# Start-up reordering, ones fill on GpSimd, output stores on the SP queue, and a two-deep product/result tail on VectorE

A Trainium2 kernel in raw Bass for eight cores, reviewed for correctness before it was run.

## The reference

~~~python
import numpy as np
import jax
import jax.numpy as jnp
def _softmax(x, axis=-1):
    return jax.nn.softmax(x, axis=axis)
def _gelu(x):
    return jax.nn.gelu(x, approximate=True)
def _silu(x):
    return jax.nn.silu(x)
def _sigmoid(x):
    return jax.nn.sigmoid(x)
def _layernorm(x, axis=-1, eps=1e-5):
    m = jnp.mean(x, axis=axis, keepdims=True)
    v = jnp.var(x, axis=axis, keepdims=True)
    return (x - m) / jnp.sqrt(v + eps)
def _scatter_add(tgt, idx, src, axis=0):
    return tgt.at[idx].add(src)
def _segment_sum(src, seg, n):
    return jax.ops.segment_sum(src, seg, n)
kernel_name = 'mk_recurrent_d1_jaxref_1024_2796e7'
def setup_inputs(seed: int = 0):
    np.random.seed(seed)
    _w = jnp.asarray
    def _L0_attn_setup():
        import jax, jax.numpy as jnp
        import numpy as np
        PALACE_N = 64
        PALACE_BLOCK = 8
        def _palace_base():
            pid = jnp.arange(PALACE_N) // PALACE_BLOCK
            intra = pid[:, None] == pid[None, :]
            return jnp.where(intra, 1.0, 0.5).astype(jnp.float32)
        def _get_mask(T, inter_palace_weight):
            base = _palace_base()
            ii = jnp.arange(T) % PALACE_N
            base_T = base[ii[:, None], ii[None, :]]
            intra = (base_T == 1.0).astype(jnp.float32)
            inter = (base_T < 1.0).astype(jnp.float32)
            return intra + jax.nn.sigmoid(inter_palace_weight) * inter
        key = jax.random.key(seed)
        ks = jax.random.split(key, 5)
        B, T, D = (4, 2048, 1024)
        x = jax.random.normal(ks[0], (B, T, D), dtype=jnp.float32)
        s = 1.0 / np.sqrt(D)
        Wq = jax.random.normal(ks[1], (D, D), dtype=jnp.float32) * s
        Wk = jax.random.normal(ks[2], (D, D), dtype=jnp.float32) * s
        Wv = jax.random.normal(ks[3], (D, D), dtype=jnp.float32) * s
        inter_palace_weight = jnp.float32(0.1)
        return {'x': x, 'Wq': Wq, 'Wk': Wk, 'Wv': Wv, 'inter_palace_weight': inter_palace_weight}
    _L0_attn_in = _L0_attn_setup()
    def _L0_ffn_setup():
        import jax, jax.numpy as jnp
        import numpy as np
        EPS = 1e-05
        def _quantize(W):
            gamma = jnp.mean(jnp.abs(W))
            return jnp.clip(jnp.round(W / (gamma + EPS)), -1.0, 1.0)
        key = jax.random.key(seed)
        k_x, k_w1, k_b1, k_w2, k_b2 = jax.random.split(key, 5)
        n_embd = 1024
        d_ff = 4 * n_embd
        B, S = (4, 4096)
        bound1 = 1.0 / np.sqrt(n_embd)
        bound2 = 1.0 / np.sqrt(d_ff)
        x = jax.random.normal(k_x, (B, S, n_embd), dtype=jnp.float32)
        W1 = jax.random.uniform(k_w1, (d_ff, n_embd), jnp.float32, -bound1, bound1)
        b1 = jax.random.uniform(k_b1, (d_ff,), jnp.float32, -bound1, bound1)
        W2 = jax.random.uniform(k_w2, (n_embd, d_ff), jnp.float32, -bound2, bound2)
        b2 = jax.random.uniform(k_b2, (n_embd,), jnp.float32, -bound2, bound2)
        return {'x': x, 'W1': W1, 'b1': b1, 'W2': W2, 'b2': b2}
    _L0_ffn_in = _L0_ffn_setup()
    _d = {
        "L0_attn_x": _L0_attn_in["x"],
        "L0_attn_Wq": _L0_attn_in["Wq"],
        "L0_attn_Wk": _L0_attn_in["Wk"],
        "L0_attn_Wv": _L0_attn_in["Wv"],
        "L0_attn_inter_palace_weight": _L0_attn_in["inter_palace_weight"],
        "L0_ffn_W1": _L0_ffn_in["W1"],
        "L0_ffn_b1": _L0_ffn_in["b1"],
        "L0_ffn_W2": _L0_ffn_in["W2"],
        "L0_ffn_b2": _L0_ffn_in["b2"],
    }
    _x0 = _d["L0_attn_x"]
    _d["L0_attn_x"] = jax.random.normal(jax.random.fold_in(jax.random.key(seed), 1), (8, 2048, 1024), dtype=_x0.dtype)
    del _x0
    return _d
def reference(L0_attn_x, L0_attn_Wq, L0_attn_Wk, L0_attn_Wv, L0_attn_inter_palace_weight, L0_ffn_W1, L0_ffn_b1, L0_ffn_W2, L0_ffn_b2):
    def _L0_attn_ref(x, Wq, Wk, Wv, inter_palace_weight):
        import jax, jax.numpy as jnp
        import numpy as np
        PALACE_N = 64
        PALACE_BLOCK = 8
        def _palace_base():
            pid = jnp.arange(PALACE_N) // PALACE_BLOCK
            intra = pid[:, None] == pid[None, :]
            return jnp.where(intra, 1.0, 0.5).astype(jnp.float32)
        def _get_mask(T, inter_palace_weight):
            base = _palace_base()
            ii = jnp.arange(T) % PALACE_N
            base_T = base[ii[:, None], ii[None, :]]
            intra = (base_T == 1.0).astype(jnp.float32)
            inter = (base_T < 1.0).astype(jnp.float32)
            return intra + jax.nn.sigmoid(inter_palace_weight) * inter
        B, T, D = x.shape
        H = 16
        hd = D // H
        scale = hd ** (-0.5)
        pmask = _get_mask(T, inter_palace_weight)
        q = (x @ Wq.T).reshape(B, T, H, hd)
        k = (x @ Wk.T).reshape(B, T, H, hd)
        v = (x @ Wv.T).reshape(B, T, H, hd)
        attn = jnp.einsum('bqhd,bkhd->bhqk', q, k) * scale
        attn = attn * pmask[None, None, :, :]
        attn = jax.nn.softmax(attn, axis=-1)
        attn = jnp.nan_to_num(attn, nan=0.0)
        out = jnp.einsum('bhqk,bkhd->bqhd', attn, v)
        return out.reshape(B, T, D)
    def _L0_ffn_ref(x, W1, b1, W2, b2):
        import jax, jax.numpy as jnp
        import numpy as np
        EPS = 1e-05
        def _quantize(W):
            gamma = jnp.mean(jnp.abs(W))
            return jnp.clip(jnp.round(W / (gamma + EPS)), -1.0, 1.0)
        Wq1 = _quantize(W1)
        Wq2 = _quantize(W2)
        h = jax.nn.relu(jnp.einsum('bsd,fd->bsf', x, Wq1) + b1)
        out = jnp.einsum('bsf,df->bsd', h, Wq2) + b2
        return out
    x = L0_attn_x
    xn = _layernorm(x, axis=-1)
    s = _L0_attn_ref(xn, L0_attn_Wq, L0_attn_Wk, L0_attn_Wv, L0_attn_inter_palace_weight)
    g = _silu(_L0_ffn_ref(xn, L0_ffn_W1, L0_ffn_b1, L0_ffn_W2, L0_ffn_b2))
    x = x + s * g
    return x
~~~

## The kernel before

This version passed the check below.

~~~python
import contextlib
import numpy as np
import concourse.bass as bass
import concourse.mybir as mybir
from concourse.bass_utils import run_bass_kernel_spmd
F32 = mybir.dt.float32
BF16 = mybir.dt.bfloat16
AF = mybir.ActivationFunctionType
ALU = mybir.AluOpType
AX = mybir.AxisListType
T, D, F = 2048, 1024, 4096
H, HD = 16, 64
HP = H // 2
DC = D // 128
KC = T // 128
TS = T // 512
NQ = 4
FCQ = F // NQ // 128
NITP = HP * TS
NGR = NITP * KC // 2
NGAM = F * D // (128 * 2048)
ARENA = 206816
XR = 4
PR = 4
QR = 4
SR = 3
GR = 3
ER = 8
PRE = [("K", 0, 0), ("Q", 0), ("K", 0, 1), ("K", 0, 2), ("K", 0, 3)]
FFN = []
for _q in range(NQ):
    FFN += [("F1", _q, fc, ts) for fc in range(FCQ) for ts in range(TS)]
    FFN += [("F2", _q, dc, ts) for dc in range(DC) for ts in range(TS)]
F_OF = {u: i for i, u in enumerate(FFN)}
THR_SLOT = (30, 58)
FFN_FROM = 32
def build_slots():
    slot = [None] * NGR
    for i in range(1, NITP):
        slot[8 * i - 3] = ("Q", i)
    for hp in range(1, HP):
        for ts, back in enumerate((16, 13, 10, 7)):
            slot[32 * hp - back] = ("K", hp, ts)
    for k in range(2):
        assert slot[THR_SLOT[k]] is None
        slot[THR_SLOT[k]] = ("THR", k)
    free = [g for g in range(NGR) if slot[g] is None]
    vs = [("V", tc) for tc in range(KC)]
    fs = list(FFN)
    for g in free:
        if vs:
            slot[g] = vs.pop(0)
        elif g >= FFN_FROM:
            slot[g] = fs.pop(0)
    return slot, fs
SLOT, TAIL = build_slots()
UNITS = PRE + [u for u in SLOT if u is not None] + TAIL
NPRE = len(PRE)
NATT = len(UNITS) - len(TAIL)
U_OF = {u: i for i, u in enumerate(UNITS)}
LASTF2 = [("F2", NQ - 1, dc, ts) for dc in range(DC) for ts in range(TS)]
BANK = [6 + i % 2 if i < NATT else (i - NATT) % 8 for i in range(len(UNITS))]
ON_ACT = {u for u in TAIL if u[0] == "F1"} | set(LASTF2)
EV_AT = {}
_n = [0, 0]
for _u in UNITS:
    _n[_u in ON_ACT] += 1
    EV_AT[_u] = _n[_u in ON_ACT]
GAM_AT = {}
for _i in range(NGAM):
    GAM_AT.setdefault(4 + (3 * _i) // 2, []).append(_i)
for _i in range(NGAM):
    GAM_AT.setdefault(29 + (7 * _i) // 4, []).append(NGAM + _i)
THR_EV = {THR_SLOT[0] + 1: 0, THR_SLOT[1] + 1: 1}
NQZ = len(FFN) // 4
def quant_after(f):
    return f // 4 + 2 if f % 4 == 1 and f // 4 + 2 < NQZ else None
STAGE = []
for _g in range(NGR + 1):
    STAGE += [("gam", i) for i in GAM_AT.get(_g, [])]
    if THR_EV.get(_g) == 0:
        STAGE += [("qz", 0), ("qz", 1)]
    if _g >= 1 and SLOT[_g - 1] in F_OF:
        if quant_after(F_OF[SLOT[_g - 1]]) is not None:
            STAGE.append(("qz", quant_after(F_OF[SLOT[_g - 1]])))
for _u in TAIL:
    if quant_after(F_OF[_u]) is not None:
        STAGE.append(("qz", quant_after(F_OF[_u])))
assert len(STAGE) == 2 * NGAM + NQZ
def perm_for(t):
    pid = (np.arange(t) % 64) // 8
    return np.argsort(pid, kind="stable")
def build_nc():
    nc = bass.Bass("TRN2", target_bir_lowering=False)
    xP = nc.dram_tensor("xP", [T, D], F32, kind="ExternalInput").ap()
    xT = nc.dram_tensor("xT", [D, T], F32, kind="ExternalInput").ap()
    wqd = nc.dram_tensor("wqb", [HP * 128, DC * 128], F32, kind="ExternalInput").ap()
    wkd = nc.dram_tensor("wkb", [HP * 128, DC * 128], F32, kind="ExternalInput").ap()
    wvd = nc.dram_tensor("wvb", [2 * 128, DC * 512], F32, kind="ExternalInput").ap()
    w1d = nc.dram_tensor("w1b", [F, D], F32, kind="ExternalInput").ap()
    w2d = nc.dram_tensor("w2b", [F, D], F32, kind="ExternalInput").ap()
    b1d = nc.dram_tensor("b1r", [128, F // 128], F32, kind="ExternalInput").ap()
    b2d = nc.dram_tensor("b2r", [128, DC], F32, kind="ExternalInput").ap()
    ipwd = nc.dram_tensor("ipw", [128, 1], F32, kind="ExternalInput").ap()
    idd = nc.dram_tensor("ident", [128, 128], BF16, kind="ExternalInput").ap()
    outT = nc.dram_tensor("outT", [D, T], F32, kind="ExternalOutput").ap()
    arena = nc.alloc_sbuf_tensor("arena", [128, ARENA], mybir.dt.uint8).ap()
    def at(off, cols, dtype):
        return arena[0:128, off:off + cols * (2 if dtype == BF16 else 4)].bitcast(dtype)
    vt = at(2 * T, HP * KC * 192, BF16)
    s_of = [at(0 if p == 0 else 2 * T + 2 * KC * 192 * (p - 1), T, BF16) for p in range(HP)]
    o = 2 * T + 2 * HP * KC * 192
    o_xn = o
    xn = at(o, DC * T, BF16)
    o += 2 * DC * T
    o_att = o
    qb = [at(o + 2048 * i, 1024, BF16) for i in range(2)]
    o += 4096
    kb = [at(o + 2 * T * i, T, BF16) for i in range(2)]
    o += 4 * T
    pt = [at(o + 2048 * i, 1024, BF16) for i in range(PR)]
    o += 2048 * PR
    wq = at(o, 1024, BF16)
    wk = at(o + 2048, 1024, BF16)
    o += 4096
    un = [at(o + 1024 * i, 512, BF16) for i in range(2)]
    lnd = at(o + 2048, 512, F32)
    rcp = at(o + 4096, 512, BF16)
    o += 5120
    xr = [at(o_xn + 2048 * i, 512, F32) for i in range(ER)]
    ot = [at(o_att + 2048 * i, 512, F32) for i in range(ER)]
    cb = at(o_att + 2048 * ER, 512, F32)
    gb = [at(o_att + 2048 * ER + 2048 + 1024 * i, 512, BF16) for i in range(2)]
    assert o_att + 2048 * ER + 4096 <= o
    o_y = o
    y = at(o, DC * T, BF16)
    o += 2 * DC * T
    o_h = o
    h = at(o, FCQ * T, BF16)
    o += 2 * FCQ * T
    gam = [at(o_y + 8192 * i, 2048, F32) for i in range(GR)]
    wv = [at(o_h + 20480, DC * 512, BF16), at(o_y + 8192 * GR, DC * 512, BF16)]
    xs = [at(o_h + 4096 * i, 1024, F32) for i in range(XR)]
    xh = [at(o_h + 16384 + 2048 * i, 1024, BF16) for i in range(2)]
    stg = [at(o + 4096 * i, 1024, F32) for i in range(SR)]
    o += 4096 * SR
    wz = [at(o + 2048 * i, 1024, BF16) for i in range(QR)]
    o += 2048 * QR
    lt = at(o, 1024, BF16)
    o += 2048
    ident = at(o, 128, BF16)
    o += 256
    b1r = at(o, F // 128, F32)
    o += 128
    b2r = at(o, DC, F32)
    o += 32
    gred = at(o, 2 * NGAM, F32)
    o += 128
    gsum = [at(o + 32 * i, 1, F32) for i in range(2)]
    thr = [at(o + 64 + 32 * i, 1, F32) for i in range(2)]
    thrn = [at(o + 128 + 32 * i, 1, F32) for i in range(2)]
    o += 192
    onesf = at(o, 128, F32)
    o += 512
    ipwt, sge, sgp, sig, epsT = [at(o + 32 * i, 1, F32) for i in range(5)]
    o += 160
    bst = [at(o + 64 * i, 12, F32) for i in range(2)]
    o += 128
    bmv = [at(o + 32 * i, 2, F32) for i in range(2)]
    lnv = [at(o + 64 + 32 * i, 1, F32) for i in range(2)]
    rsd = [at(o + 128 + 32 * i, 1, F32) for i in range(2)]
    o += 192
    biasm4 = at(o, 1, F32)
    o += 32
    assert o <= ARENA, o
    PS = nc.alloc_psum_tensor("PS", [128, 4096], F32).ap()
    PSh = PS.bitcast(BF16)
    def bank(i):
        return PS[:, 512 * i:512 * (i + 1)]
    def v_a(hp, kc):
        return vt[:, 192 * (hp * KC + kc):192 * (hp * KC + kc) + 128]
    def v_b(hp, kc):
        return vt[:, 192 * (hp * KC + kc) + 64:192 * (hp * KC + kc) + 192]
    def v_heads(half, kc):
        return vt.rearrange("p (h k a c) -> p h k a c", h=HP, k=KC, a=3)[:, 4 * half:4 * half + 4, kc, 0:3:2, :]
    es = contextlib.ExitStack()
    def sem(name):
        return es.enter_context(nc.semaphore(name))
    d_id, d_b1, d_b2, d_ipw = sem("d_id"), sem("d_b1"), sem("d_b2"), sem("d_ipw")
    d_x = [sem(f"d_x{i}") for i in range(XR)]
    d_wv = [sem(f"d_wv{i}") for i in range(2)]
    d_wq, d_wk = sem("d_wq"), sem("d_wk")
    d_gam = [sem(f"d_gam{i}") for i in range(GR)]
    d_stg = [sem(f"d_stg{i}") for i in range(SR)]
    d_xr = [sem(f"d_xr{i}") for i in range(ER)]
    d_out = [sem(f"d_out{i}") for i in range(ER)]
    p_tr, p_v, p_u, p_s, p_pv = sem("p_tr"), sem("p_v"), sem("p_u"), sem("p_s"), sem("p_pv")
    a_sg, a_lnv, a_rs, a_xn, a_v = sem("a_sg"), sem("a_lnv"), sem("a_rs"), sem("a_xn"), sem("a_v")
    a_exp, a_ln, a_rc, a_u = sem("a_exp"), sem("a_ln"), sem("a_rc"), sem("a_u")
    v_c, v_sg, v_st, v_mv, v_xh = sem("v_c"), sem("v_sg"), sem("v_st"), sem("v_mv"), sem("v_xh")
    v_u, v_n, v_s = sem("v_u"), sem("v_n"), sem("v_s")
    v_gam, v_gs, v_thr, v_lt, v_qz = sem("v_gam"), sem("v_gs"), sem("v_thr"), sem("v_lt"), sem("v_qz")
    v_cb, v_o = sem("v_cb"), sem("v_o")
    def wait_out_of_psum(e, units):
        on_v = [EV_AT[u] for u in units if u not in ON_ACT]
        on_a = [EV_AT[u] for u in units if u in ON_ACT]
        if on_v:
            e.wait_ge(v_u, max(on_v))
        if on_a:
            e.wait_ge(a_u, max(on_a))
    def sync_program(e):
        e.dma_start(out=xs[0][:], in_=xP[0:128, :]).then_inc(d_x[0], 16)
        e.dma_start(out=ident[:], in_=idd[:]).then_inc(d_id, 16)
        e.dma_start(out=ipwt[:], in_=ipwd[:]).then_inc(d_ipw, 16)
        e.dma_start(out=b1r[:], in_=b1d[:]).then_inc(d_b1, 16)
        e.dma_start(out=b2r[:], in_=b2d[:]).then_inc(d_b2, 16)
        for tc in range(1, KC):
            if tc >= XR:
                e.wait_ge(v_xh, tc - XR + 1)
            e.dma_start(out=xs[tc % XR][:], in_=xP[tc * 128:(tc + 1) * 128, :]).then_inc(d_x[tc % XR], 16)
        for kind, i in STAGE:
            if kind == "gam":
                src = (w1d if i < NGAM else w2d)[256 * (i % NGAM):256 * (i % NGAM + 1), :]
                if i >= GR:
                    e.wait_ge(v_gam, i - GR + 1)
                e.dma_start(out=gam[i % GR][:], in_=src.rearrange("(b p) n -> p b n", p=128)
                            ).then_inc(d_gam[i % GR], 16)
            else:
                qi, j = i // 16, i % 16
                row = (qi * 8 + j % 8) * 128
                if i >= SR:
                    e.wait_ge(v_qz, i - SR + 1)
                e.dma_start(out=stg[i % SR][:], in_=(w1d if j < 8 else w2d)[row:row + 128, :]
                            ).then_inc(d_stg[i % SR], 16)
    def gpsimd_program(e):
        e.dma_start(out=wv[0][:], in_=wvd[0:128, :]).then_inc(d_wv[0], 16)
        e.dma_start(out=wk[:], in_=wkd[0:128, :]).then_inc(d_wk, 16)
        e.dma_start(out=wq[:], in_=wqd[0:128, :]).then_inc(d_wq, 16)
        e.wait_ge(v_xh, KC - 4)
        e.dma_start(out=wv[1][:], in_=wvd[128:256, :]).then_inc(d_wv[1], 16)
        for hp in range(1, HP):
            e.wait_ge(p_u, U_OF[("K", hp - 1, TS - 1)] + 1)
            e.dma_start(out=wk[:], in_=wkd[hp * 128:(hp + 1) * 128, :]).then_inc(d_wk, 16)
            e.wait_ge(p_u, U_OF[("Q", hp * TS - 1)] + 1)
            e.dma_start(out=wq[:], in_=wqd[hp * 128:(hp + 1) * 128, :]).then_inc(d_wq, 16)
        e.wait_ge(v_s, NITP)
        e.wait_ge(p_u, U_OF[("F1", NQ - 1, FCQ - 1, TS - 1)] + 1)
        for i in range(len(LASTF2) + ER):
            if i >= ER:
                n = i - ER
                dc, ts = LASTF2[n][2], LASTF2[n][3]
                e.wait_ge(v_o, n + 1)
                e.dma_start(out=outT[dc * 128:(dc + 1) * 128, ts * 512:(ts + 1) * 512],
                            in_=ot[n % ER][:]).then_inc(d_out[n % ER], 16)
            if i < len(LASTF2):
                dc, ts = LASTF2[i][2], LASTF2[i][3]
                e.dma_start(out=xr[i % ER][:], in_=xT[dc * 128:(dc + 1) * 128, ts * 512:(ts + 1) * 512]
                            ).then_inc(d_xr[i % ER], 16)
        for i in range(ER):
            e.wait_ge(d_out[i], 16 * (len(LASTF2) // ER))
    def tensor_program(e):
        def unit(u):
            i = U_OF[u]
            out = bank(BANK[i])
            before = [j for j in range(i) if BANK[j] == BANK[i]]
            if before:
                wait_out_of_psum(e, [UNITS[before[-1]]])
            if u[0] == "K":
                hp, ts = u[1], u[2]
                if ts == 0:
                    e.wait_ge(d_wk, 16 * (hp + 1))
                for c in range(DC):
                    mm = e.matmul(out, wk[:, c * 128:(c + 1) * 128],
                                  xn[:, c * T + ts * 512:c * T + (ts + 1) * 512],
                                  start=(c == 0), stop=(c == DC - 1))
            elif u[0] == "Q":
                hp, ts = u[1] // TS, u[1] % TS
                if ts == 0:
                    e.wait_ge(d_wq, 16 * (hp + 1))
                for c in range(DC):
                    mm = e.matmul(out, wq[:, c * 128:(c + 1) * 128],
                                  xn[:, c * T + ts * 512:c * T + (ts + 1) * 512],
                                  start=(c == 0), stop=(c == DC - 1))
            elif u[0] == "V":
                tc = u[1]
                if tc == 0:
                    e.wait_ge(d_wv[1], 16)
                for c in range(DC):
                    mm = e.matmul(out, xn[:, c * T + tc * 128:c * T + (tc + 1) * 128],
                                  wv[1][:, c * 512:(c + 1) * 512],
                                  start=(c == 0), stop=(c == DC - 1))
            elif u[0] == "THR":
                e.wait_ge(v_gs, u[1] + 1)
                mm = e.matmul(out[:, 0:1], onesf[:], gsum[u[1]][:], start=True, stop=True)
            elif u[0] == "F1":
                n = F_OF[u] // 4
                ts = u[3]
                if ts == 0:
                    e.wait_ge(v_qz, n + 1)
                for c in range(DC):
                    mm = e.matmul(out, wz[n % QR][:, c * 128:(c + 1) * 128],
                                  xn[:, c * T + ts * 512:c * T + (ts + 1) * 512],
                                  start=(c == 0), stop=(c == DC - 1))
            else:
                n = F_OF[u] // 4
                qi, dc, ts = u[1], u[2], u[3]
                last = qi == NQ - 1
                if ts == 0:
                    e.wait_ge(v_qz, n + 1)
                if dc == 0:
                    wait_out_of_psum(e, [("F1", qi, fc, ts) for fc in range(FCQ)])
                if last:
                    wait_out_of_psum(e, [("F2", qi - 1, dc, ts)])
                    e.matmul(out, ident[:], y[:, dc * T + ts * 512:dc * T + (ts + 1) * 512],
                             start=True, stop=False)
                for c in range(FCQ):
                    mm = e.matmul(out, wz[n % QR][:, c * 128:(c + 1) * 128],
                                  h[:, c * T + ts * 512:c * T + (ts + 1) * 512],
                                  start=(c == 0 and not last), stop=(c == FCQ - 1))
            mm.then_inc(p_u, 1)
        def transposes(tc):
            e.wait_ge(v_xh, tc + 1)
            if tc >= 2:
                e.wait_ge(a_xn, tc - 1)
            for c in range(DC):
                mm = e.transpose(PSh[:, 1024 * (tc % 2) + 128 * c:1024 * (tc % 2) + 128 * (c + 1)],
                                 xh[tc % 2][:, c * 128:(c + 1) * 128], ident[:])
            mm.then_inc(p_tr, 1)
        def v_first(tc):
            e.wait_ge(a_xn, tc + 1)
            if tc >= 2:
                e.wait_ge(a_v, tc - 1)
            for c in range(DC):
                mm = e.matmul(bank(2 + tc % 2), xn[:, c * T + tc * 128:c * T + (tc + 1) * 128],
                              wv[0][:, c * 512:(c + 1) * 512], start=(c == 0), stop=(c == DC - 1))
            mm.then_inc(p_v, 1)
        e.wait_ge(d_id, 16)
        for tc in range(KC):
            transposes(tc)
            if tc == 1:
                e.wait_ge(d_wv[0], 16)
            if tc >= 1:
                v_first(tc - 1)
            if tc >= 4 and tc % 4 == 0:
                unit(("K", 0, tc // 4 - 1))
                if tc == 4:
                    unit(("Q", 0))
        v_first(KC - 1)
        unit(("K", 0, TS - 1))
        def scores(g):
            itp, j = g // 8, g % 8
            hp, qs = itp // TS, itp % TS
            if g == 0:
                e.wait_ge(a_xn, KC)
                e.wait_ge(a_v, KC)
            if j == 0:
                wait_out_of_psum(e, [("Q", itp)])
            if j % 2 == 0 and qs == 0:
                wait_out_of_psum(e, [("K", hp, j // 2)])
            q0, q1 = 256, 768
            step = None
            if j // 2 == qs:
                q0, step = (0, 512) if j % 2 == 0 else (256, 512)
            for kc in (2 * j, 2 * j + 1):
                gi = itp * KC + kc
                b = 2 * (kc % 2)
                if gi >= 2:
                    e.wait_ge(a_exp, gi - 1)
                for hh in range(2):
                    rows = slice(64 * hh, 64 * hh + 64)
                    if step is None:
                        rhs = qb[itp % 2][rows, q0:q1]
                    else:
                        rhs = qb[itp % 2].rearrange("p (b s c) -> p b s c", b=2, s=2)[rows, :, q0 // 256, :]
                    mm = e.matmul(bank(b + hh), kb[hp % 2][rows, kc * 128:(kc + 1) * 128], rhs,
                                  start=True, stop=True, tile_position=(64 * hh, 0))
                mm.then_inc(p_s, 1)
        def pv(g):
            itp, j = g // 8, g % 8
            hp = itp // TS
            if j == 0 and itp >= 1:
                e.wait_ge(v_n, 2 * itp)
                e.wait_ge(a_ln, 2 * itp)
            if g == HP // 2 * TS * 8:
                wait_out_of_psum(e, [("V", tc) for tc in range(KC)])
            for kc in (2 * j, 2 * j + 1):
                gi = itp * KC + kc
                e.wait_ge(a_exp, gi + 1)
                e.matmul(bank(4), v_a(hp, kc), pt[gi % PR][:, 0:512], start=(kc == 0), stop=(kc == KC - 1))
                e.matmul(bank(5), v_b(hp, kc), pt[gi % PR][:, 512:1024], start=(kc == 0),
                         stop=(kc == KC - 1)).then_inc(p_pv, 1)
        e.wait_ge(v_c, 4)
        for g in range(NGR):
            scores(g)
            if g >= 1:
                pv(g - 1)
            if SLOT[g] is not None:
                unit(SLOT[g])
        pv(NGR - 1)
        for n, u in enumerate(TAIL):
            if n == 0:
                e.wait_ge(a_exp, NITP * KC)
            if n == 4:
                e.wait_ge(v_n, 2 * NITP)
                e.wait_ge(a_ln, 2 * NITP)
            unit(u)
    def scalar_program(e):
        e.wait_ge(d_ipw, 16)
        e.activation(out=sge[:], in_=ipwt[:], func=AF.Exp, scale=-1.0).then_inc(a_sg, 1)
        def to_xn(tc):
            e.wait_ge(p_tr, tc + 1)
            e.activation(out=xn.rearrange("p (c t) -> p c t", c=DC)[:, :, tc * 128:(tc + 1) * 128],
                         in_=PSh[:, 1024 * (tc % 2):1024 * (tc % 2 + 1)].rearrange("p (c t) -> p c t", c=DC),
                         func=AF.Copy).then_inc(a_xn, 1)
        def to_vt(tc):
            e.wait_ge(p_v, tc + 1)
            e.activation(out=v_heads(0, tc), in_=bank(2 + tc % 2).rearrange("p (h a c) -> p h a c", h=4, a=2),
                         func=AF.Copy).then_inc(a_v, 1)
        e.wait_ge(v_c, 2)
        for tc in range(KC):
            e.wait_ge(v_mv, tc + 1)
            e.activation(out=lnv[tc % 2][:], in_=bmv[tc % 2][:, 1:2], func=AF.Ln,
                         bias=epsT[:, 0:1]).then_inc(a_lnv, 1)
            e.wait_ge(a_lnv, tc + 1)
            if tc >= 2:
                e.wait_ge(v_xh, tc - 1)
            e.activation(out=rsd[tc % 2][:], in_=lnv[tc % 2][:], func=AF.Exp, scale=-0.5).then_inc(a_rs, 1)
            if tc >= 1:
                to_xn(tc - 1)
            if tc >= 2:
                to_vt(tc - 2)
        to_xn(KC - 1)
        to_vt(KC - 2)
        to_vt(KC - 1)
        def exps(gi):
            b = 1024 * (gi % 2)
            e.wait_ge(p_s, gi + 1)
            if gi >= PR:
                e.wait_ge(p_pv, gi - PR + 1)
            e.activation(out=pt[gi % PR][:], in_=PS[:, b:b + 1024], func=AF.Exp,
                         scale=0.125, bias=biasm4[:, 0:1]).then_inc(a_exp, 1)
        def ln_den(itp):
            e.wait_ge(p_pv, (itp + 1) * KC)
            e.activation(out=lnd[0:64, :], in_=bank(4)[64:128, :], func=AF.Ln).then_inc(a_ln, 1)
            e.activation(out=lnd[64:128, :], in_=bank(5)[0:64, :], func=AF.Ln).then_inc(a_ln, 1)
        def recip(itp):
            e.wait_ge(a_ln, 2 * itp + 2)
            if itp >= 1:
                e.wait_ge(v_s, itp)
            e.activation(out=rcp[:], in_=lnd[:], func=AF.Exp, scale=-1.0).then_inc(a_rc, 1)
        for g in range(NGR):
            exps(2 * g)
            if g >= 8 and g % 8 == 0:
                ln_den(g // 8 - 1)
            exps(2 * g + 1)
            if g >= 8 and g % 8 == 1:
                recip(g // 8 - 1)
        ln_den(NITP - 1)
        recip(NITP - 1)
        e.wait_ge(d_b1, 16)
        for u in TAIL:
            if u[0] == "F1":
                qi, fc, ts = u[1], u[2], u[3]
                e.wait_ge(p_u, U_OF[u] + 1)
                e.activation(out=h[:, fc * T + ts * 512:fc * T + (ts + 1) * 512], in_=bank(BANK[U_OF[u]]),
                             func=AF.Relu, bias=b1r[:, qi * FCQ + fc:qi * FCQ + fc + 1]).then_inc(a_u, 1)
            elif u in ON_ACT:
                n = LASTF2.index(u)
                e.wait_ge(p_u, U_OF[u] + 1)
                if n >= 2:
                    e.wait_ge(v_cb, n - 1)
                else:
                    e.wait_ge(v_s, NITP)
                e.activation(out=gb[n % 2][:], in_=bank(BANK[U_OF[u]]), func=AF.Silu).then_inc(a_u, 1)
    def vector_program(e):
        e.memset(epsT[:], 1e-5).then_inc(v_c, 1)
        e.memset(biasm4[:], -4.0).then_inc(v_c, 1)
        e.memset(vt.rearrange("p (h a c) -> p h a c", a=3, c=64)[:, :, 1, :], 1.0).then_inc(v_c, 1)
        e.memset(onesf[:], 1.0).then_inc(v_c, 1)
        def stats(tc):
            e.wait_ge(d_x[tc % XR], 16 * (tc // XR + 1))
            for i in range(2):
                e.bn_stats(out=bst[tc % 2][:, 6 * i:6 * i + 6],
                           in_=xs[tc % XR][:, 512 * i:512 * i + 512]).then_inc(v_st, 1)
            e.wait_ge(v_st, 2 * tc + 2)
            if tc >= 2:
                e.wait_ge(a_lnv, tc - 1)
            e.bn_aggr(out=bmv[tc % 2][:], in_=bst[tc % 2][:]).then_inc(v_mv, 1)
        def normalise(tc):
            e.wait_ge(a_rs, tc + 1)
            e.wait_ge(v_mv, tc + 1)
            if tc >= 2:
                e.wait_ge(p_tr, tc - 1)
            e.tensor_scalar(out=xh[tc % 2][:], in0=xs[tc % XR][:], scalar1=bmv[tc % 2][:, 0:1],
                            scalar2=rsd[tc % 2][:, 0:1], op0=ALU.subtract, op1=ALU.mult).then_inc(v_xh, 1)
        def out_of_psum(u):
            i = U_OF[u]
            src = bank(BANK[i])
            e.wait_ge(p_u, i + 1)
            if u[0] == "K":
                hp, ts = u[1], u[2]
                if hp >= 2:
                    e.wait_ge(p_s, (hp - 1) * TS * KC)
                e.tensor_copy(out=kb[hp % 2][:, ts * 512:(ts + 1) * 512], in_=src).then_inc(v_u, 1)
            elif u[0] == "Q":
                itp = u[1]
                if itp == 0:
                    e.wait_ge(v_sg, 2)
                if itp >= 2:
                    e.wait_ge(p_s, (itp - 1) * KC)
                e.tensor_single_scalar(out=qb[itp % 2][:, 256:768], in_=src, scalar=sig[:, 0:1], op=ALU.mult)
                e.tensor_copy(out=qb[itp % 2].rearrange("p (a c) -> p a c", a=4)[:, 0:4:3, :],
                              in_=src.rearrange("p (a c) -> p a c", a=2)).then_inc(v_u, 1)
            elif u[0] == "V":
                e.tensor_copy(out=v_heads(1, u[1]), in_=src.rearrange("p (h a c) -> p h a c", h=4, a=2)).then_inc(v_u, 1)
            elif u[0] == "THR":
                k = u[1]
                e.tensor_scalar(out=thr[k][:], in0=src[:, 0:1], scalar1=0.5 / (D * F), scalar2=0.5e-5,
                                op0=ALU.mult, op1=ALU.add).then_inc(v_u, 1)
                e.wait_ge(v_u, EV_AT[u])
                e.tensor_single_scalar(out=thrn[k][:], in_=thr[k][:], scalar=-1.0, op=ALU.mult).then_inc(v_thr, 1)
            elif u[0] == "F1":
                qi, fc, ts = u[1], u[2], u[3]
                if F_OF[u] == 0:
                    e.wait_ge(d_b1, 16)
                e.tensor_scalar(out=h[:, fc * T + ts * 512:fc * T + (ts + 1) * 512], in0=src,
                                scalar1=b1r[:, qi * FCQ + fc:qi * FCQ + fc + 1], scalar2=0.0,
                                op0=ALU.add, op1=ALU.max).then_inc(v_u, 1)
            else:
                qi, dc, ts = u[1], u[2], u[3]
                yt = y[:, dc * T + ts * 512:dc * T + (ts + 1) * 512]
                if qi == 0:
                    if (dc, ts) == (0, 0):
                        e.wait_ge(d_b2, 16)
                    e.tensor_single_scalar(out=yt, in_=src, scalar=b2r[:, dc:dc + 1], op=ALU.add).then_inc(v_u, 1)
                else:
                    e.wait_ge(v_u, EV_AT[("F2", qi - 1, dc, ts)])
                    e.tensor_tensor(out=yt, in0=yt, in1=src, op=ALU.add).then_inc(v_u, 1)
        def absolute_sum(i):
            e.wait_ge(d_gam[i % GR], 16 * (i // GR + 1))
            e.tensor_reduce(out=gred[:, i:i + 1], in_=gam[i % GR][:], axis=AX.X, op=ALU.add,
                            apply_absolute_value=True).then_inc(v_gam, 1)
            if i % NGAM == NGAM - 1:
                k = i // NGAM
                e.wait_ge(v_gam, i + 1)
                e.tensor_reduce(out=gsum[k][:], in_=gred[:, k * NGAM:(k + 1) * NGAM], axis=AX.X,
                                op=ALU.add).then_inc(v_gs, 1)
        def quantise(n):
            k = n // 8 % 2
            e.wait_ge(v_thr, k + 1)
            e.wait_ge(d_stg[n % SR], 16 * (n // SR + 1))
            if n >= 1:
                e.wait_ge(v_qz, n)
            e.tensor_single_scalar(out=lt[:], in_=stg[n % SR][:], scalar=thrn[k][:, 0:1],
                                   op=ALU.is_lt).then_inc(v_lt, 1)
            e.wait_ge(v_lt, n + 1)
            if n >= QR:
                e.wait_ge(p_u, U_OF[FFN[4 * (n - QR) + 3]] + 1)
            e.scalar_tensor_tensor(out=wz[n % QR][:], in0=stg[n % SR][:], scalar=thr[k][:, 0:1], in1=lt[:],
                                   op0=ALU.is_gt, op1=ALU.subtract).then_inc(v_qz, 1)
        def numerators(itp):
            e.wait_ge(p_pv, (itp + 1) * KC)
            e.tensor_copy(out=un[itp % 2][0:64, :], in_=bank(4)[0:64, :]).then_inc(v_n, 1)
            e.tensor_copy(out=un[itp % 2][64:128, :], in_=bank(5)[64:128, :]).then_inc(v_n, 1)
        def attended(itp):
            hp, qs = itp // TS, itp % TS
            e.wait_ge(a_rc, itp + 1)
            e.wait_ge(v_n, 2 * itp + 2)
            e.tensor_tensor(out=s_of[hp][:, qs * 512:(qs + 1) * 512], in0=un[itp % 2][:],
                            in1=rcp[:], op=ALU.mult).then_inc(v_s, 1)
        def result(n):
            dc, ts = LASTF2[n][2], LASTF2[n][3]
            e.wait_ge(a_u, EV_AT[LASTF2[n]])
            if n == 0:
                e.wait_ge(v_s, NITP)
            if n >= 1:
                e.wait_ge(v_o, n)
            e.tensor_tensor(out=cb[:], in0=gb[n % 2][:], in1=s_of[dc][:, ts * 512:(ts + 1) * 512],
                            op=ALU.mult).then_inc(v_cb, 1)
            e.wait_ge(d_xr[n % ER], 16 * (n // ER + 1))
            if n >= ER:
                e.wait_ge(d_out[n % ER], 16 * (n // ER))
            e.wait_ge(v_cb, n + 1)
            e.tensor_tensor(out=ot[n % ER][:], in0=cb[:], in1=xr[n % ER][:], op=ALU.add).then_inc(v_o, 1)
        stats(0)
        for tc in range(KC):
            if tc + 1 < KC:
                stats(tc + 1)
            normalise(tc)
            if tc == 0:
                e.wait_ge(a_sg, 1)
                e.tensor_single_scalar(out=sgp[:], in_=sge[:], scalar=1.0, op=ALU.add).then_inc(v_sg, 1)
                e.wait_ge(v_sg, 1)
                e.reciprocal(out=sig[:], in_=sgp[:]).then_inc(v_sg, 1)
            if tc >= 6 and tc % 4 == 2:
                out_of_psum(("K", 0, tc // 4 - 1))
                if tc == 6:
                    out_of_psum(("Q", 0))
        out_of_psum(("K", 0, TS - 1))
        for g in range(NGR + 1):
            done = SLOT[g - 1] if g >= 1 else None
            if done is not None:
                out_of_psum(done)
            if g >= 8 and g % 8 == 0:
                numerators(g // 8 - 1)
            if g >= 8 and g % 8 == 2:
                attended(g // 8 - 1)
            for i in GAM_AT.get(g, []):
                absolute_sum(i)
            if THR_EV.get(g) == 0:
                quantise(0)
                quantise(1)
            if done in F_OF and quant_after(F_OF[done]) is not None:
                quantise(quant_after(F_OF[done]))
        attended(NITP - 1)
        for u in TAIL:
            if u not in ON_ACT:
                out_of_psum(u)
            elif u[0] == "F2":
                result(LASTF2.index(u))
            if quant_after(F_OF[u]) is not None:
                quantise(quant_after(F_OF[u]))
    with nc.Block() as block:
        block.tensor(tensor_program)
        block.scalar(scalar_program)
        block.vector(vector_program)
        block.sync(sync_program)
        block.gpsimd(gpsimd_program)
    es.close()
    return nc
def _blocks(wT, rows, cols):
    k, n = wT.shape[0] // rows, wT.shape[1] // cols
    return np.ascontiguousarray(wT.reshape(k, rows, n, cols).transpose(2, 1, 0, 3)).reshape(n * rows, k * cols)
def _prep_inputs(x, Wq, Wk, Wv, ipw, W1, b1, W2, b2):
    import ml_dtypes
    perm = perm_for(T)
    wqb = _blocks(np.asarray(Wq, dtype=np.float32).T, 128, 128)
    wkb = _blocks(np.asarray(Wk, dtype=np.float32).T, 128, 128)
    wvb = _blocks(np.asarray(Wv, dtype=np.float32).T, 128, 512)
    w1b = _blocks(np.asarray(W1, dtype=np.float32).T, 128, 128)
    w2T = np.asarray(W2, dtype=np.float32).T
    w2b = np.concatenate([_blocks(w2T[q * (F // NQ):(q + 1) * (F // NQ)], 128, 128) for q in range(NQ)])
    b1r = np.ascontiguousarray(np.asarray(b1, dtype=np.float32).reshape(F // 128, 128).T)
    b2r = np.ascontiguousarray(np.asarray(b2, dtype=np.float32).reshape(D // 128, 128).T)
    ipw_ = np.full((128, 1), np.asarray(ipw, dtype=np.float32).reshape(()), dtype=np.float32)
    ident = np.eye(128, dtype=ml_dtypes.bfloat16)
    x = np.asarray(x, dtype=np.float32)
    in_maps = []
    for c in range(x.shape[0]):
        xP = np.ascontiguousarray(x[c][perm])
        in_maps.append({"xP": xP, "xT": np.ascontiguousarray(xP.T), "wqb": wqb, "wkb": wkb, "wvb": wvb,
                        "w1b": w1b, "w2b": w2b, "b1r": b1r, "b2r": b2r, "ipw": ipw_, "ident": ident})
    return in_maps, perm
def kernel(L0_attn_x, L0_attn_Wq, L0_attn_Wk, L0_attn_Wv, L0_attn_inter_palace_weight,
           L0_ffn_W1, L0_ffn_b1, L0_ffn_W2, L0_ffn_b2):
    in_maps, perm = _prep_inputs(L0_attn_x, L0_attn_Wq, L0_attn_Wk, L0_attn_Wv,
                                 L0_attn_inter_palace_weight, L0_ffn_W1, L0_ffn_b1,
                                 L0_ffn_W2, L0_ffn_b2)
    nc = build_nc()
    B = len(in_maps)
    res = run_bass_kernel_spmd(nc, in_maps, core_ids=list(range(B)))
    out = np.empty((B, T, D), dtype=np.float32)
    for c in range(B):
        out[c][perm] = np.asarray(res.results[c]["outT"]).T
    return out
~~~

## The change

The change shortens both ends of the kernel. At the start, the x tiles go ahead of the small constants, the fill of ones in `vt` moves to GpSimd, and the sigmoid work moves to a later trip. At the end, `cb` gets two buffers so that the multiply for tile n is issued before the add for tile n-1. The output stores move from GpSimd to the SP queue, so that `xr` loads and `outT` stores no longer share one instruction stream.

~~~diff
--- before.py
+++ after.py
@@ -128,11 +128,11 @@
     rcp = at(o + 4096, 512, BF16)
     o += 5120
     xr = [at(o_xn + 2048 * i, 512, F32) for i in range(ER)]
     ot = [at(o_att + 2048 * i, 512, F32) for i in range(ER)]
-    cb = at(o_att + 2048 * ER, 512, F32)
-    gb = [at(o_att + 2048 * ER + 2048 + 1024 * i, 512, BF16) for i in range(2)]
-    assert o_att + 2048 * ER + 4096 <= o
+    cb = [at(o_att + 2048 * (ER + i), 512, F32) for i in range(2)]
+    gb = [at(o_att + 2048 * (ER + 2) + 1024 * i, 512, BF16) for i in range(2)]
+    assert o_att + 2048 * (ER + 3) <= o
     o_y = o
     y = at(o, DC * T, BF16)
     o += 2 * DC * T
     o_h = o
@@ -200,25 +200,27 @@
     v_c, v_sg, v_st, v_mv, v_xh = sem("v_c"), sem("v_sg"), sem("v_st"), sem("v_mv"), sem("v_xh")
     v_u, v_n, v_s = sem("v_u"), sem("v_n"), sem("v_s")
     v_gam, v_gs, v_thr, v_lt, v_qz = sem("v_gam"), sem("v_gs"), sem("v_thr"), sem("v_lt"), sem("v_qz")
     v_cb, v_o = sem("v_cb"), sem("v_o")
+    g_one = sem("g_one")
     def wait_out_of_psum(e, units):
         on_v = [EV_AT[u] for u in units if u not in ON_ACT]
         on_a = [EV_AT[u] for u in units if u in ON_ACT]
         if on_v:
             e.wait_ge(v_u, max(on_v))
         if on_a:
             e.wait_ge(a_u, max(on_a))
     def sync_program(e):
-        e.dma_start(out=xs[0][:], in_=xP[0:128, :]).then_inc(d_x[0], 16)
-        e.dma_start(out=ident[:], in_=idd[:]).then_inc(d_id, 16)
-        e.dma_start(out=ipwt[:], in_=ipwd[:]).then_inc(d_ipw, 16)
-        e.dma_start(out=b1r[:], in_=b1d[:]).then_inc(d_b1, 16)
-        e.dma_start(out=b2r[:], in_=b2d[:]).then_inc(d_b2, 16)
-        for tc in range(1, KC):
+        for tc in range(KC):
             if tc >= XR:
                 e.wait_ge(v_xh, tc - XR + 1)
             e.dma_start(out=xs[tc % XR][:], in_=xP[tc * 128:(tc + 1) * 128, :]).then_inc(d_x[tc % XR], 16)
+            if tc == 0:
+                e.dma_start(out=ident[:], in_=idd[:]).then_inc(d_id, 16)
+            if tc == XR - 1:
+                e.dma_start(out=ipwt[:], in_=ipwd[:]).then_inc(d_ipw, 16)
+                e.dma_start(out=b1r[:], in_=b1d[:]).then_inc(d_b1, 16)
+                e.dma_start(out=b2r[:], in_=b2d[:]).then_inc(d_b2, 16)
         for kind, i in STAGE:
             if kind == "gam":
                 src = (w1d if i < NGAM else w2d)[256 * (i % NGAM):256 * (i % NGAM + 1), :]
                 if i >= GR:
@@ -231,9 +233,18 @@
                 if i >= SR:
                     e.wait_ge(v_qz, i - SR + 1)
                 e.dma_start(out=stg[i % SR][:], in_=(w1d if j < 8 else w2d)[row:row + 128, :]
                             ).then_inc(d_stg[i % SR], 16)
+        for i, u in enumerate(LASTF2):
+            dc, ts = u[2], u[3]
+            e.wait_ge(v_o, i + 1)
+            e.dma_start(out=outT[dc * 128:(dc + 1) * 128, ts * 512:(ts + 1) * 512],
+                        in_=ot[i % ER][:]).then_inc(d_out[i % ER], 16)
+        for i in range(ER):
+            e.wait_ge(d_out[i], 16 * (len(LASTF2) // ER))
     def gpsimd_program(e):
+        e.memset(vt.rearrange("p (h a c) -> p h a c", a=3, c=64)[:, :, 1, :], 1.0).then_inc(g_one, 1)
+        e.wait_ge(d_x[0], 16)
         e.dma_start(out=wv[0][:], in_=wvd[0:128, :]).then_inc(d_wv[0], 16)
         e.dma_start(out=wk[:], in_=wkd[0:128, :]).then_inc(d_wk, 16)
         e.dma_start(out=wq[:], in_=wqd[0:128, :]).then_inc(d_wq, 16)
         e.wait_ge(v_xh, KC - 4)
@@ -242,23 +253,15 @@
             e.wait_ge(p_u, U_OF[("K", hp - 1, TS - 1)] + 1)
             e.dma_start(out=wk[:], in_=wkd[hp * 128:(hp + 1) * 128, :]).then_inc(d_wk, 16)
             e.wait_ge(p_u, U_OF[("Q", hp * TS - 1)] + 1)
             e.dma_start(out=wq[:], in_=wqd[hp * 128:(hp + 1) * 128, :]).then_inc(d_wq, 16)
-        e.wait_ge(v_s, NITP)
         e.wait_ge(p_u, U_OF[("F1", NQ - 1, FCQ - 1, TS - 1)] + 1)
-        for i in range(len(LASTF2) + ER):
+        for i, u in enumerate(LASTF2):
+            dc, ts = u[2], u[3]
             if i >= ER:
-                n = i - ER
-                dc, ts = LASTF2[n][2], LASTF2[n][3]
-                e.wait_ge(v_o, n + 1)
-                e.dma_start(out=outT[dc * 128:(dc + 1) * 128, ts * 512:(ts + 1) * 512],
-                            in_=ot[n % ER][:]).then_inc(d_out[n % ER], 16)
-            if i < len(LASTF2):
-                dc, ts = LASTF2[i][2], LASTF2[i][3]
-                e.dma_start(out=xr[i % ER][:], in_=xT[dc * 128:(dc + 1) * 128, ts * 512:(ts + 1) * 512]
-                            ).then_inc(d_xr[i % ER], 16)
-        for i in range(ER):
-            e.wait_ge(d_out[i], 16 * (len(LASTF2) // ER))
+                e.wait_ge(v_o, i - ER + 1)
+            e.dma_start(out=xr[i % ER][:], in_=xT[dc * 128:(dc + 1) * 128, ts * 512:(ts + 1) * 512]
+                        ).then_inc(d_xr[i % ER], 16)
     def tensor_program(e):
         def unit(u):
             i = U_OF[u]
             out = bank(BANK[i])
@@ -388,9 +391,10 @@
                 e.wait_ge(a_exp, gi + 1)
                 e.matmul(bank(4), v_a(hp, kc), pt[gi % PR][:, 0:512], start=(kc == 0), stop=(kc == KC - 1))
                 e.matmul(bank(5), v_b(hp, kc), pt[gi % PR][:, 512:1024], start=(kc == 0),
                          stop=(kc == KC - 1)).then_inc(p_pv, 1)
-        e.wait_ge(v_c, 4)
+        e.wait_ge(v_c, 3)
+        e.wait_ge(g_one, 1)
         for g in range(NGR):
             scores(g)
             if g >= 1:
                 pv(g - 1)
@@ -404,10 +408,8 @@
                 e.wait_ge(v_n, 2 * NITP)
                 e.wait_ge(a_ln, 2 * NITP)
             unit(u)
     def scalar_program(e):
-        e.wait_ge(d_ipw, 16)
-        e.activation(out=sge[:], in_=ipwt[:], func=AF.Exp, scale=-1.0).then_inc(a_sg, 1)
         def to_xn(tc):
             e.wait_ge(p_tr, tc + 1)
             e.activation(out=xn.rearrange("p (c t) -> p c t", c=DC)[:, :, tc * 128:(tc + 1) * 128],
                          in_=PSh[:, 1024 * (tc % 2):1024 * (tc % 2 + 1)].rearrange("p (c t) -> p c t", c=DC),
@@ -428,8 +430,11 @@
             if tc >= 1:
                 to_xn(tc - 1)
             if tc >= 2:
                 to_vt(tc - 2)
+            if tc == XR:
+                e.wait_ge(d_ipw, 16)
+                e.activation(out=sge[:], in_=ipwt[:], func=AF.Exp, scale=-1.0).then_inc(a_sg, 1)
         to_xn(KC - 1)
         to_vt(KC - 2)
         to_vt(KC - 1)
         def exps(gi):
@@ -474,9 +479,8 @@
                 e.activation(out=gb[n % 2][:], in_=bank(BANK[U_OF[u]]), func=AF.Silu).then_inc(a_u, 1)
     def vector_program(e):
         e.memset(epsT[:], 1e-5).then_inc(v_c, 1)
         e.memset(biasm4[:], -4.0).then_inc(v_c, 1)
-        e.memset(vt.rearrange("p (h a c) -> p h a c", a=3, c=64)[:, :, 1, :], 1.0).then_inc(v_c, 1)
         e.memset(onesf[:], 1.0).then_inc(v_c, 1)
         def stats(tc):
             e.wait_ge(d_x[tc % XR], 16 * (tc // XR + 1))
             for i in range(2):
@@ -567,28 +571,27 @@
             e.wait_ge(a_rc, itp + 1)
             e.wait_ge(v_n, 2 * itp + 2)
             e.tensor_tensor(out=s_of[hp][:, qs * 512:(qs + 1) * 512], in0=un[itp % 2][:],
                             in1=rcp[:], op=ALU.mult).then_inc(v_s, 1)
-        def result(n):
+        def product(n):
             dc, ts = LASTF2[n][2], LASTF2[n][3]
             e.wait_ge(a_u, EV_AT[LASTF2[n]])
             if n == 0:
                 e.wait_ge(v_s, NITP)
-            if n >= 1:
-                e.wait_ge(v_o, n)
-            e.tensor_tensor(out=cb[:], in0=gb[n % 2][:], in1=s_of[dc][:, ts * 512:(ts + 1) * 512],
+            e.tensor_tensor(out=cb[n % 2][:], in0=gb[n % 2][:], in1=s_of[dc][:, ts * 512:(ts + 1) * 512],
                             op=ALU.mult).then_inc(v_cb, 1)
+        def result(n):
             e.wait_ge(d_xr[n % ER], 16 * (n // ER + 1))
             if n >= ER:
                 e.wait_ge(d_out[n % ER], 16 * (n // ER))
             e.wait_ge(v_cb, n + 1)
-            e.tensor_tensor(out=ot[n % ER][:], in0=cb[:], in1=xr[n % ER][:], op=ALU.add).then_inc(v_o, 1)
+            e.tensor_tensor(out=ot[n % ER][:], in0=cb[n % 2][:], in1=xr[n % ER][:], op=ALU.add).then_inc(v_o, 1)
         stats(0)
         for tc in range(KC):
             if tc + 1 < KC:
                 stats(tc + 1)
             normalise(tc)
-            if tc == 0:
+            if tc == XR + 1:
                 e.wait_ge(a_sg, 1)
                 e.tensor_single_scalar(out=sgp[:], in_=sge[:], scalar=1.0, op=ALU.add).then_inc(v_sg, 1)
                 e.wait_ge(v_sg, 1)
                 e.reciprocal(out=sig[:], in_=sgp[:]).then_inc(v_sg, 1)
@@ -616,11 +619,15 @@
         for u in TAIL:
             if u not in ON_ACT:
                 out_of_psum(u)
             elif u[0] == "F2":
-                result(LASTF2.index(u))
+                n = LASTF2.index(u)
+                product(n)
+                if n >= 1:
+                    result(n - 1)
             if quant_after(F_OF[u]) is not None:
                 quantise(quant_after(F_OF[u]))
+        result(len(LASTF2) - 1)
     with nc.Block() as block:
         block.tensor(tensor_program)
         block.scalar(scalar_program)
         block.vector(vector_program)
~~~

## The check

The check is the build for the chip, then a run in the instruction-level simulator with its race detector on. The run must end, and the outputs must be finite and agree with the reference within bounds. The ways it can end:

A. it passes
B. a data race: two accesses to the same memory (SBUF, PSUM or DRAM) that nothing orders, a PSUM bank conflict among them
C. a semaphore race: a wait that different increments can meet, or an increment or clear that is not ordered with a wait and can change what the wait sees
D. deadlock or hang: instructions wait on each other for ever, whether the build finds the cycle, the simulator stops, or the run times out
E. NaN or inf turns up in an output or on the way
F. wrong values: finite, but they differ from the reference by more than the check allows
G. a read of memory that was never written or still holds another tile's data, or an access out of bounds
H. the build refuses the kernel: no space, an operand or instruction that the hardware rules do not allow, or a check of the builder such as low-precision accumulation
I. the chip stops the program with an error

## The review, before the run

**Tail, SP against VectorE (least trusted).** The `outT` stores now sit in `sync_program` after the whole `for kind, i in STAGE` loop. SP is in order, so no store is issued until the last weight tile, `("qz", 63)`, has been issued.

- With `SR = 3`, that load waits at `e.wait_ge(v_qz, i - SR + 1)`, which is `v_qz >= 61`. It needs `quantise(60)` to have finished.
- `quant_after(f)` returns `f // 4 + 2` when `f % 4 == 1`, so `quantise(60)` follows f = 233.
- `FFN` has 64 units per quarter, so `LASTF2` covers f = 224..255, and f = 233 is n = 9.

VectorE's order at n = 9 is `product(9)`, `result(8)`, then `quantise(60)`.

- `result(8)` has n >= ER = 8, so it waits `e.wait_ge(d_out[n % ER], 16 * (n // ER))`, which is `d_out[0] >= 16`.
- The store of tile 0 must increment `d_out[0]` first, and that store stands behind the `STAGE` loop on SP.

The cycle closes: SP waits for `v_qz` 61, `quantise(60)` stands behind `result(8)`, `result(8)` waits for `d_out[0]`, and its store stands behind SP's wait.

The earlier steps do not relieve it. Stage 61 needs `quantise(58)` (n = 1) and stage 62 needs `quantise(59)` (n = 5); both pass. Stage 63 stops with `v_qz` at 60. Before the change, GpSimd issued the stores and had no `v_qz` wait, so the cycle did not exist.

**`cb` reuse.** `product(n)` overwrites `cb[n % 2]`, which `result(n-2)` has just read. The old `v_o` wait is gone, and usually no semaphore stands between the two. Both are VectorE instructions in program order, a write after a read, so the stream itself should order them. A strict detector could object at `product(3)`, before the stall. The read after write is guarded by `e.wait_ge(v_cb, n + 1)`.

**Arena overlays.** Safe. `cb[0]` and `cb[1]` lie on `pt[2]` and `pt[3]`, and VectorE has already waited for every `p_pv` in `numerators`. `gb` now lies exactly on `wq` (offset 20480 to 22528 from `o_att`). Its first Silu write waits for a `p_u` later than every Q unit, and the PE waited for each `wq` load. The new assert holds: 22528 <= 29696.

**`xr` loads without the `v_s` wait.** Safe. `xr` overlays only `xn`, whose last reader is the last F1 unit, and the `p_u` wait names that unit. Reuse waits `v_o >= i - ER + 1`.

**Ones fill on GpSimd.** Safe. The PE waits `g_one` before the attention loop. The V evacuations and `attended` follow through `p_u` and `p_pv`. The early `to_vt` writes use thirds 0 and 2 of each 192-column block, while the fill uses third 1.

**`v_c` counts.** Three increments remain. ScalarE's wait for 2 covers `epsT` and `biasm4`, and the PE's wait for 3 covers `onesf`.

**GpSimd's wait on `d_x[0] >= 16`.** The second load on that semaphore follows `v_xh >= 1`, which follows completion of the first, so only the first load can meet the wait.

**Sigmoid move.** ScalarE emits `a_sg` at tc = 4. VectorE waits after `normalise(5)`, which already needs ScalarE's tc = 5. `sig` is first used at tc = 6, behind `v_sg >= 2`. No cycle here.

**Numerics, layouts, build.** The arithmetic and dtypes are unchanged. The GpSimd memset touches SBUF only.

A: 2%, B: 9%, C: 1%, D: 85%, E: 0%, F: 1%, G: 1%, H: 1%, I: 0%

Forecast: D

## The result

The version failed with a data race.

~~~text
RaceCondition: Single-core race (core 0)
WRITE(arena) without proper synchronization with prior op READ(arena) which is DVE instruction #630, but this WRITE is only synchronized with DVE instructions through #627.
Prior Instruction I-10332 : DVE TensorTensor out=[dt.float32@arena_set+22016:[[51704, 128], [1, 512]]] in=[dt.float32@arena_set+26112:[[51704, 128], [1, 512]], dt.float32@arena_set+13824:[[51704, 128], [1, 512]]] op=AluOpType.add  update:S[v_o]++1
Current Instruction I-10334 : DVE TensorTensor out=[dt.float32@arena_set+26112:[[51704, 128], [1, 512]]] in=[dt.bfloat16@arena_set+53760:[[103408, 128], [1, 512]], dt.bfloat16@arena_set+1536:[[103408, 128], [1, 512]]] op=AluOpType.mult  update:S[v_cb]++1
~~~

## The repair

A later version passed the same check. Against the failing version:

~~~diff
--- before.py
+++ after.py
@@ -129,9 +129,9 @@
     o += 5120
     xr = [at(o_xn + 2048 * i, 512, F32) for i in range(ER)]
     ot = [at(o_att + 2048 * i, 512, F32) for i in range(ER)]
-    cb = [at(o_att + 2048 * (ER + i), 512, F32) for i in range(2)]
-    gb = [at(o_att + 2048 * (ER + 2) + 1024 * i, 512, BF16) for i in range(2)]
-    assert o_att + 2048 * (ER + 3) <= o
+    cb = [at(o_att + 2048 * (ER + i), 512, F32) for i in range(3)]
+    gb = [at(o_att + 2048 * (ER + 3) + 1024 * i, 512, BF16) for i in range(2)]
+    assert o_att + 2048 * (ER + 4) <= o
     o_y = o
     y = at(o, DC * T, BF16)
     o += 2 * DC * T
@@ -234,13 +234,6 @@
                     e.wait_ge(v_qz, i - SR + 1)
                 e.dma_start(out=stg[i % SR][:], in_=(w1d if j < 8 else w2d)[row:row + 128, :]
                             ).then_inc(d_stg[i % SR], 16)
-        for i, u in enumerate(LASTF2):
-            dc, ts = u[2], u[3]
-            e.wait_ge(v_o, i + 1)
-            e.dma_start(out=outT[dc * 128:(dc + 1) * 128, ts * 512:(ts + 1) * 512],
-                        in_=ot[i % ER][:]).then_inc(d_out[i % ER], 16)
-        for i in range(ER):
-            e.wait_ge(d_out[i], 16 * (len(LASTF2) // ER))
     def gpsimd_program(e):
         e.memset(vt.rearrange("p (h a c) -> p h a c", a=3, c=64)[:, :, 1, :], 1.0).then_inc(g_one, 1)
         e.wait_ge(d_x[0], 16)
@@ -462,6 +455,11 @@
                 recip(g // 8 - 1)
         ln_den(NITP - 1)
         recip(NITP - 1)
+        def send(n):
+            dc, ts = LASTF2[n][2], LASTF2[n][3]
+            e.wait_ge(v_o, n + 1)
+            e.dma_start(out=outT[dc * 128:(dc + 1) * 128, ts * 512:(ts + 1) * 512],
+                        in_=ot[n % ER][:]).then_inc(d_out[n % ER], 16)
         e.wait_ge(d_b1, 16)
         for u in TAIL:
             if u[0] == "F1":
@@ -477,6 +475,12 @@
                 else:
                     e.wait_ge(v_s, NITP)
                 e.activation(out=gb[n % 2][:], in_=bank(BANK[U_OF[u]]), func=AF.Silu).then_inc(a_u, 1)
+                if n >= 3:
+                    send(n - 3)
+        for n in range(len(LASTF2) - 3, len(LASTF2)):
+            send(n)
+        for i in range(ER):
+            e.wait_ge(d_out[i], 16 * (len(LASTF2) // ER))
     def vector_program(e):
         e.memset(epsT[:], 1e-5).then_inc(v_c, 1)
         e.memset(biasm4[:], -4.0).then_inc(v_c, 1)
@@ -577,14 +581,16 @@
             e.wait_ge(a_u, EV_AT[LASTF2[n]])
             if n == 0:
                 e.wait_ge(v_s, NITP)
-            e.tensor_tensor(out=cb[n % 2][:], in0=gb[n % 2][:], in1=s_of[dc][:, ts * 512:(ts + 1) * 512],
+            if n >= 3:
+                e.wait_ge(v_o, n - 2)
+            e.tensor_tensor(out=cb[n % 3][:], in0=gb[n % 2][:], in1=s_of[dc][:, ts * 512:(ts + 1) * 512],
                             op=ALU.mult).then_inc(v_cb, 1)
         def result(n):
             e.wait_ge(d_xr[n % ER], 16 * (n // ER + 1))
             if n >= ER:
                 e.wait_ge(d_out[n % ER], 16 * (n // ER))
             e.wait_ge(v_cb, n + 1)
-            e.tensor_tensor(out=ot[n % ER][:], in0=cb[n % 2][:], in1=xr[n % ER][:], op=ALU.add).then_inc(v_o, 1)
+            e.tensor_tensor(out=ot[n % ER][:], in0=cb[n % 3][:], in1=xr[n % ER][:], op=ALU.add).then_inc(v_o, 1)
         stats(0)
         for tc in range(KC):
             if tc + 1 < KC:
~~~

## Which parts matter

Each of these was run through the same check:

- only the part of the repair at lines 580 to 580 (from `e.tensor_tensor(out=cb[n % 2][:], in0=gb[n % 2][:], in1=s_of[dc][:, ts`) of the failing version: was refused by the build ("IndexError: list index out of range /   line 668, in kernel: nc = build_nc() /   line 635, in build_nc: block.vector(vector_program)")
- only the part of the repair at lines 587 to 587 (from `e.tensor_tensor(out=ot[n % ER][:], in0=cb[n % 2][:], in1=xr[n % ER][:]`) of the failing version: was refused by the build ("IndexError: list index out of range /   line 666, in kernel: nc = build_nc() /   line 633, in build_nc: block.vector(vector_program)")
- the repair without its part at lines 132 to 134 (from `cb = [at(o_att + 2048 * (ER + i), 512, F32) for i in range(2)]`) of the failing version: was refused by the build ("IndexError: list index out of range /   line 672, in kernel: nc = build_nc() /   line 639, in build_nc: block.vector(vector_program)")
- the repair without its part at lines 237 to 243 (from `for i, u in enumerate(LASTF2):`) of the failing version: failed with a data race ("RaceCondition: Single-core race (core 0) / READ(arena) without proper synchronization with prior op WRITE(arena) which is DVE instruction #650, but this READ is only synchronized with DVE instructions through #648. The current op is SDMA packets on HWDGE queue of SP (qSPDynamicHW) engines 0,1,2,3,4,5,6,7,8,9,10,11,12,13,14,15 (#117 on engine 0). / Prior Instruction I-10468 : DVE TensorTensor out=[dt.float32@arena_set+22016:[[51704, 128], [1, 512]]] in=[dt.float32@arena_set+25600:[[51704, 128], [1, 512]], dt.float32@arena_set+13824:[[51704, 128], [1, 512]")
- the repair without its part at lines 480 to 480 (from `def vector_program(e):`) of the failing version: deadlocked ("DeadlockException: Deadlock detected! / simulate(): machine quiescent with 5 timeline(s) still parked — deadlock: /   core 0 I-10380: parked on SemWait { wait: SyncWait { sync_type: semaphore, id: 126, ant_name: Some("d_out0"), wait_mode: sem_ge_imm, wait_value: Some(16), wait_reg: None }, receive_overhead_ns: 11 }")
- the repair without its part at lines 587 to 587 (from `e.tensor_tensor(out=ot[n % ER][:], in0=cb[n % 2][:], in1=xr[n % ER][:]`) of the failing version: failed with a data race ("RaceCondition: Single-core race (core 0) / READ(arena) without proper synchronization with prior op WRITE(arena) which is DVE instruction #631, but this READ is only synchronized with DVE instructions through #629. / Prior Instruction I-10407 : DVE TensorTensor out=[dt.float32@arena_set+25600:[[51704, 128], [1, 512]]] in=[dt.bfloat16@arena_set+54784:[[103408, 128], [1, 512]], dt.bfloat16@arena_set+1536:[[103408, 128], [1, 512]]] op=AluOpType.mult  update:S[v_cb]++1")

## Why

**The fault.** `cb` became two buffers, and the rewrite dropped the old guard `e.wait_ge(v_o, n)` without putting another in its place. `product(n)` writes `cb[n % 2]`, which `result(n-2)` reads. VectorE issues product(n-2), product(n-1), result(n-2), product(n), and no wait in `product` covers `result(n-2)`.

**Which trip.** In fp32 elements `o_att` is 21504, so `cb[0]` is at 25600 and `cb[1]` at 26112. `ot[1]` is at 22016 and `xr[1]` at 13824. The prior add is therefore a result with `cb[1]`, `ot[1]` and `xr[1]`. The current multiply reads `gb[1]` (bf16 offset 53760) and `s_of[0]` at column 1536, so dc = 0, ts = 3, n = 3. This is `product(3)` overwriting what `result(1)` reads.

**The numbers.** The VectorE order is product(1), result(0), the two instructions of `quantise(58)`, product(2), result(1), product(3). With `result(1)` as #630, `product(2)` is #629 and the `lt` comparison of `quantise(58)` is #627.

- The wait on `v_lt` inside `quantise(58)` covers #627.
- The Silu for n = 3 waits `v_cb >= 2`, which is `product(1)`, an earlier instruction.
- The only wait of `result(1)` on a VectorE semaphore is also `v_cb >= 2`.

So #627 is the furthest point covered, as the message says.

The repair run without its line 587 part agrees with this count. There `result(2)` reads `cb[0]` just after `product(3)`, #631, wrote it, and its wait covers VectorE only through `product(2)`, #629.

**What cures it.** The repair adds `e.wait_ge(v_o, n - 2)` for n >= 3 and three buffers. `product(n)` now overwrites what `result(n-3)` read, and `v_o` reaches n-2 exactly when that add completes. This is a real ordering, not a silencing.

Three buffers alone would not do, by the same count (not run). `product(4)` would overwrite `cb[1]`, read by #630, with coverage only through #629. A smaller repair of this race keeps two buffers and adds `if n >= 2: e.wait_ge(v_o, n - 1)` (not run). The third buffer moves the wait off the add immediately in front.

The allocation and the two index changes must go together. Either index change alone, or the repair without the allocation, ends in "IndexError: list index out of range". No run separates the wait from the third buffer.

**The stores are a second fault.** Moving them from SP to ScalarE has nothing to do with the `cb` race. On SP the store loop stands after the `STAGE` loop, whose last load waits `v_qz >= 61`. On VectorE `quantise(60)` stands after `result(8)`, and `result(8)` waits `d_out[0] >= 16`, which the store of tile 0 must raise first (the later stores on `d_out[0]` come after `result(8)`). By the code the failing version would stop there, but the race ended the run first, so that stop was not run.

Two runs bear on it:

- With the SP stores kept beside ScalarE's, an SP store of `ot[1]` is covered only through #648. By the count, #648 is the second instruction of `quantise(60)` and #650 is `result(9)`. The SP stores do start only after `v_qz` 61. That run also got past `product(3)`, so the `cb` race was gone.
- With no store issued at all, the run parks on `d_out0` at 16.

With only the `cb` guard fixed, then, the version should still deadlock (not run).

## On a chip

The evidence does not settle whether the `cb` overwrite does harm. The Trainium skill's page "VectorE: DVE Perf Modes" reports stale same-engine reads after writes between consecutive instructions with no semaphore, but gives no measurement of a write after a read between two instructions. The store cycle would hang a chip too; this rests on the code alone.

## The review in hindsight

The review found the right pair and the right trip: "A strict detector could object at `product(3)`, before the stall." It then gave B 9%, because it assumed "Both are VectorE instructions in program order, a write after a read, so the stream itself should order them." That was not checked against the kernel's own practice.

The version before guarded this very reuse with `e.wait_ge(v_o, n)`. `quantise` guards the same pattern on `lt` with `if n >= 1:` and `e.wait_ge(v_qz, n)`, a VectorE wait on VectorE's own earlier read. Those lines show that program order was not being relied on. Having seen that the old `v_o` wait was gone, the next question was which semaphore now covers `result(1)`.

The cycle behind D follows from the code, and the run with the SP stores kept supports its first half. It lies at `result(8)`, later than `product(3)`, so the order of the two faults decided the letter.

## What to carry to other kernels

When a buffer goes from one slot to several, write down for each write the last reader of that slot and the semaphore value that reader raises, even when both run on one engine: this checker does not accept program order on VectorE as ordering. A removed wait needs one with the new distance in its place, unless another wait or an explicit drain is shown to cover that reader. When stores move to another queue, check what already stands in front of them there. With two faults in hand, forecast the one that is reached first.
